# A change to a kernel

A Trainium2 kernel in raw Bass. Each change is traced through the code before it is run; then its result is given, and at the end why.

## The inputs

From the reference program:

~~~python
kernel_name = 'mk_adj_resnorm_d2_adj_512_899bd4'
~~~

The reference program's inputs, by name, type and shape:

~~~text
x: float32 [32, 512, 512]
adj: float32 [512, 512]
L0_gnn_weight: float32 [512, 512]
L0_gnn_bias: float32 [512]
L1_gnn_w_qkv: float32 [512, 1536]
L1_gnn_w_proj: float32 [512, 512]
L1_gnn_b_proj: float32 [512]
L1_gnn_ln_gamma: float32 [512]
L1_gnn_ln_beta: float32 [512]
~~~

## The kernel

This version passes the check below. Parts that the changes do not touch are left out, as marked.

~~~python
from contextlib import ExitStack
import concourse.bass as bass
from concourse import mybir
F32 = mybir.dt.float32
F32R = mybir.dt.float32r
BF16 = mybir.dt.bfloat16
ALU = mybir.AluOpType
ACT = mybir.ActivationFunctionType
P = 128
EPS = 1e-5
MASKED = -1.0e30
def graph_layers(nc, x, adj, w0, b0, wqkv, wproj, bproj, gamma, beta, out):
    B, N, D = x.shape
    T = N // P
    HEAD = 64
# ... lines 16 to 22 stand in the diff
        return m.rearrange("(t p) d -> p t d", p=P)
    def f32(ap):
        return ap.bitcast(F32)
    with ExitStack() as whole:
        def keep(name, shape, dt):
            return whole.enter_context(nc.sbuf_tensor(name, shape, dt))
        w_hi = keep("w_hi", [P, 4, T, D], F32R)
        w_lo = keep("w_lo", [P, 4, T, D], F32R)
        mask_bias = keep("mask_bias", [P, T, N], BF16)
        ident = keep("ident", [P, P], F32)
# ... lines 33 to 39 stand in the diff
                return first.enter_context(nc.sbuf_tensor(name, shape, dt))
            def sem(name):
                return first.enter_context(nc.semaphore(name))
            adjt_hi = sb("adjt_hi", [P, T, N], F32R)
            adjt_lo = sb("adjt_lo", [P, T, N], F32R)
# ... lines 45 to 50 stand in the diff
            x_lo = sb("x_lo", [P, T, D], F32R)
            yt_hi = sb("yt_hi", [P, T, N], F32R)
# ... lines 53 to 58 stand in the diff
            mean_var = sb("mean_var", [P, T, 2], F32)
            var_eps = sb("var_eps", [P, T], F32)
# ... lines 61 to 72 left out
            sources = [rows(adj), rows(w0)] + [rows(wqkv[:, i * D:(i + 1) * D]) for i in range(3)] + [rows(wproj)]
            parts = [None, (w0_hi[:], w0_lo[:])] + [(w_hi[:, i], w_lo[:, i]) for i in range(4)]
            with nc.Block() as block:
                @block.sync
                def _(sp):
                    for c in range(6):
                        if c == 3:
                            sp.wait_ge(adj_turned, T)
                            sp.wait_ge(mask_made, 1)
                        elif c > 3:
                            sp.wait_ge(lo_made, c - 3)
                        sp.dma_start(stage[c % 3][:], sources[c]).then_inc(chunk_in[c % 3], 16)
                    for row, src in ((b0_row[:, 0, :], b0), (bproj_row[:], bproj), (gamma_row[:], gamma),
                                     (beta_row[:], beta)):
                        sp.dma_start(row, src.partition_broadcast(P)).then_inc(rows_in, 16)
                    sp.wait_ge(rows_in, 64)
# ... lines 89 to 96 left out
                def _(pe):
                    pe.wait_ge(ident_made, 2)
                    pe.wait_ge(chunk_in[0], 16)
                    for m in range(T):
                        for n in range(T):
                            last = pe.transpose(psum[m][:, n * P:(n + 1) * P], stage[0][:, n, m * P:(m + 1) * P],
                                                ident[:])
                        last.then_inc(adj_turned, 1)
                @block.scalar
                def _(act):
                    for m in range(T):
                        act.wait_ge(adj_turned, m + 1)
                        act.activation(adjt_hi[:, m, :], psum[m][:], ACT.Copy).then_inc(adjt_hi_made, 1)
                    for c in range(1, 6):
                        act.wait_ge(chunk_in[c % 3], 16 * (c // 3 + 1))
                        act.activation(parts[c][0], stage[c % 3][:], ACT.Copy).then_inc(hi_made, 1)
                @block.vector
                def _(dve):
# ... lines 115 to 117 left out
                    for m in range(T):
                        dve.wait_ge(adjt_hi_made, m + 1)
                        dve.tensor_tensor(adjt_lo[:, m, :], psum[m][:], f32(adjt_hi[:, m, :]), ALU.subtract)\
                            .then_inc(adjt_lo_made, 1)
                    for c in range(1, 6):
                        dve.wait_ge(hi_made, c)
                        dve.tensor_tensor(parts[c][1], stage[c % 3][:], f32(parts[c][0]), ALU.subtract)\
# ... lines 125 to 137 left out
            shift_made = sem("shift_made")
            u_made = sem("u_made")
# ... lines 140 to 146 stand in the diff
            with nc.Block() as block:
                @block.sync
                def _(sp):
                    def store_ut(b, j):
                        cols = slice(j * P, (j + 1) * P)
# ... lines 152 to 160 stand in the diff
                    def batch(b, first=False, last=False):
                        if not last:
                            load_x(b + 1)
                        if not first:
# ... lines 165 to 172 stand in the diff
                        batch(b)
# ... lines 174 to 184 stand in the diff
                            pool.wait_ge(res_made, b * 4)
                        pool.tensor_tensor(xb[:], x_in[:], b0_row[:].to_broadcast((P, T, D)), ALU.add)\
                            .then_inc(xb_made, 1)
                        for j in range(T):
# ... lines 189 to 194 stand in the diff
                @block.tensor
                def _(pe):
                    def y(b, j, first=False):
                        bank = yz_bank[j]
                        if not first:
                            pe.wait_ge(res_made, b * 4 + (j - 3))
                        n = 0
                        for a, c in ((x_hi, adjt_hi), (x_hi, adjt_lo), (x_lo, adjt_hi)):
                            if j == 0 and c is adjt_hi:
                                pe.wait_ge(xhi_made if a is x_hi else xlo_made, b * 4 + 4)
                            for m in range(T):
                                last = pe.matmul(bank[:], a[:, m, j * P:(j + 1) * P], c[:, m, :],
                                                 start=n == 0, stop=n == 11)
                                n += 1
                        last.then_inc(yz_done, 1)
                    def z(b, j):
                        bank = yz_bank[j]
                        for m in range(T):
                            if j == 0:
                                pe.wait_ge(ylo_made, b * 4 + (m + 1))
                            for i, (a, c) in enumerate(((yt_hi, w0_hi), (yt_hi, w0_lo), (yt_lo, w0_hi))):
                                last = pe.matmul(bank[:], a[:, m, j * P:(j + 1) * P], c[:, m, :],
                                                 start=m == 0 and i == 0, stop=m == 3 and i == 2)
                        last.then_inc(yz_done, 1)
                    def turn(b, j, free=True):
                        pe.wait_ge(u_made, b * 4 + (j + 1))
                        if free:
                            pe.wait_ge(utlo_made, b * 4 + (j - 1))
                        for d in range(T):
                            last = pe.transpose(turn_bank[j % 2][:, d * P:(d + 1) * P], u[:, j, d * P:(d + 1) * P],
                                                ident[:])
                        last.then_inc(u_turned, 1)
                    def batch(b, first=False):
# ... lines 228 to 240 left out
                        turn(b, 1, free=not first)
                    batch(0, first=True)
                    with pe.Fori(1, B, 1) as b:
                        batch(b)
                    turn(B - 1, 2)
                    turn(B - 1, 3)
                @block.scalar
                def _(act):
                    def x_hi_part(b):
                        act.wait_ge(x_loaded, b * 16 + 16)
                        for m in range(T):
                            act.activation(x_hi[:, m, :], x_in[:, m, :], ACT.Copy).then_inc(xhi_made, 1)
                    def y_hi_part(b, j):
                        act.wait_ge(yz_done, b * 8 + (j + 1))
                        act.activation(yt_hi[:, j, :], yz_bank[j][:], ACT.Copy).then_inc(yhi_made, 1)
                    def normalise(b, j):
                        act.wait_ge(shift_made, b * 4 + (j + 1))
                        act.activation(u[:, j, :], res[:, j % 2, :], ACT.Identity, bias=shift[:, j:j + 1],
                                       scale=rstd[:, j:j + 1]).then_inc(u_made, 1)
                    def ut_hi_part(b, j):
                        act.wait_ge(u_turned, b * 4 + (j + 1))
                        if not (isinstance(b, int) and b == 0):
                            act.wait_ge(ut_stored[j], b * 32)
                        act.activation(ut_hi[:, :, j * P:(j + 1) * P],
                                       turn_bank[j % 2][:].rearrange("p (d n) -> p d n", d=T), ACT.Copy)\
                            .then_inc(uthi_made, 1)
                    def batch(b, first=False, last=False):
                        for j in range(T):
                            y_hi_part(b, j)
                            if not first and j < 2:
                                ut_hi_part(b - 1, j + 2)
# ... lines 272 to 278 stand in the diff
                        ut_hi_part(b, 0)
                        normalise(b, 2)
# ... lines 281 to 283 left out
                    batch(0, first=True)
                    batch(1)
                    with act.Fori(2, B - 1, 1) as b:
                        batch(b)
                    batch(B - 1, last=True)
                    ut_hi_part(B - 1, 2)
                    ut_hi_part(B - 1, 3)
                @block.vector
                def _(dve):
                    def x_lo_part(b, m):
                        dve.wait_ge(xhi_made, b * 4 + (m + 1))
                        dve.tensor_tensor(x_lo[:, m, :], x_in[:, m, :], f32(x_hi[:, m, :]), ALU.subtract)\
                            .then_inc(xlo_made, 1)
                    def y_lo_part(b, j):
                        dve.wait_ge(yhi_made, b * 4 + (j + 1))
                        dve.tensor_tensor(yt_lo[:, j, :], yz_bank[j][:], f32(yt_hi[:, j, :]), ALU.subtract)\
                            .then_inc(ylo_made, 1)
                    def row_stats(b, j, free=True):
# ... lines 302 to 304 left out
                        if free:
                            dve.wait_ge(u_made, b * 4 + (j - 1))
                        dve.tensor_tensor(res[:, j % 2, :], yz_bank[j][:], xb[:, j, :], ALU.add)\
# ... lines 308 to 316 left out
                    def row_shift(b, j):
                        dve.wait_ge(rstd_made, b * 4 + (j + 1))
                        dve.tensor_scalar(shift[:, j:j + 1], mean_var[:, j, 0:1], rstd[:, j:j + 1], -1.0,
                                          ALU.mult, ALU.mult).then_inc(shift_made, 1)
                    def ut_lo_part(b, j):
                        dve.wait_ge(uthi_made, b * 4 + (j + 1))
                        cols = slice(j * P, (j + 1) * P)
                        dve.tensor_tensor(ut_lo[:, :, cols], turn_bank[j % 2][:].rearrange("p (d n) -> p d n", d=T),
                                          f32(ut_hi[:, :, cols]), ALU.subtract).then_inc(utlo_made, 1)
                    def batch(b, first=False, last=False):
# ... lines 327 to 343 left out
                        row_shift(b, 2)
                        row_stats(b, 3)
                        ut_lo_part(b, 1)
                        row_shift(b, 3)
                    for m in range(T):
                        x_lo_part(0, m)
                    batch(0, first=True)
                    with dve.Fori(1, B - 1, 1) as b:
                        batch(b)
                    batch(B - 1, last=True)
                    ut_lo_part(B - 1, 2)
                    ut_lo_part(B - 1, 3)
        with ExitStack() as second:
            def sb(name, shape, dt):
                return second.enter_context(nc.sbuf_tensor(name, shape, dt))
            def sem(name):
                return second.enter_context(nc.semaphore(name))
            xt_hi = sb("xt_hi", [P, T, N], F32R)
            xt_lo = sb("xt_lo", [P, T, N], F32R)
            q_hi = sb("q_hi", [P, PAIRS, N], F32R)
            q_lo = sb("q_lo", [P, PAIRS, N], F32R)
            k_hi = sb("k_hi", [P, PAIRS, N], F32R)
            k_lo = sb("k_lo", [P, PAIRS, N], F32R)
            v = sb("v", [P, T, 2 * PAIRS, 2, HEAD], F32R)
            probs = sb("probs", [P, 2, 2, N], F32)
            pt_hi = sb("pt_hi", [P, 2, T, N], F32R)
            pt_lo = sb("pt_lo", [P, 2, T, N], F32R)
            ot_hi = sb("ot_hi", [P, PAIRS, N], F32R)
            ot_lo = sb("ot_lo", [P, PAIRS, N], F32R)
# ... lines 373 to 378 stand in the diff
            stats = sb("o_stats", [P, T, 2, 6], F32)
            mean_var = sb("o_mean_var", [P, T, 2, 2], F32)
# ... lines 381 to 383 left out
            s_bank, t_bank, o_bank, g_bank = psum[0:2], psum[2:4], psum[4:6], psum[6:8]
            STEPS = PAIRS * T
# ... lines 386 to 395 left out
            ot_half = sem("ot_half")
            ot_summed = sem("ot_summed")
# ... lines 398 to 406 stand in the diff
            mean_made = [sem(f"o_mean_made{i}") for i in range(2)]
            eps_added = [sem(f"o_eps_added{i}") for i in range(2)]
            rstd_made = [sem(f"o_rstd_made{i}") for i in range(2)]
            shift_made = sem("o_shift_made")
# ... lines 411 to 449 stand in the diff
                    def normalise(b, k):
                        pool.wait_ge(inv_made, b * STEPS + (k + 1))
                        strip, rest = slice(0, STRIP), slice(STRIP, N)
                        pool.tensor_tensor(probs[:, k % 2, 0, strip], probs[:, k % 2, 0, strip],
                                           inv_sums[:, k % 4, 0:1].to_broadcast((P, STRIP)), ALU.mult)
                        for a, cols in ((0, rest), (1, slice(0, N))):
                            pool.tensor_scalar(probs[:, k % 2, a, cols], probs[:, k % 2, a, cols],
                                               inv_sums[:, k % 4, a:a + 1], 0.0, ALU.mult, ALU.add)\
                                .then_inc(probs_made, 1)
                    def power(b, n, i):
# ... lines 460 to 483 stand in the diff
                        batch(b)
                    batch(B - 1, more=False)
                    batch(B, attend=False)
                @block.tensor
                def _(pe):
# ... lines 489 to 495 stand in the diff
                                pe.wait_ge(max_found, b * 32 + (2 * k + a - 1))
                        for i, (l, r) in enumerate(parts):
                            for a in range(2):
                                h = slice(a * HEAD, (a + 1) * HEAD)
                                last = pe.matmul(s_bank[a][:], l[h, pair, n * P:(n + 1) * P], r[h, pair, :],
                                                 start=i == 0, stop=i == 2)
                                if i == 2:
                                    last.then_inc(scores_made, 1)
                    def turn(b, k):
                        for a in range(2):
                            pe.wait_ge(probs_made, b * 32 + (2 * k + a + 1))
                            if not (isinstance(b, int) and b * STEPS + k == 0):
                                pe.wait_ge(ptlo_made, b * 32 + (2 * k + a - 1))
                            for m in range(T):
                                last = pe.transpose(t_bank[a][:, m * P:(m + 1) * P],
                                                    probs[:, k % 2, a, m * P:(m + 1) * P], ident[:])
                            last.then_inc(probs_turned, 1)
                    def attend_v(b, p):
                        for a in range(2):
# ... lines 515 to 521 stand in the diff
                                w = v[:, m, 2 * p + a, :, :].rearrange("p s d -> p (s d)")
                                pe.matmul(o_bank[a][:], w, pt_hi[:, a, m, :], start=m == 0, stop=False)
                                last = pe.matmul(o_bank[a][:], w, pt_lo[:, a, m, :], start=False, stop=m == T - 1)
                            last.then_inc(pv_done, 1)
                    def qk_matmuls(b, first, count, begin=False):
                        for g in range(first, first + count):
                            i, (m, s) = g // 12, divmod(g % 12, 3)
                            if g == 0:
# ... lines 530 to 538 stand in the diff
                            a, c = ((w_hi, xt_hi), (w_hi, xt_lo), (w_lo, xt_hi))[s]
# ... lines 540 to 593 stand in the diff
                        for a in range(2):
# ... lines 595 to 598 left out
                    def pt_hi_part(b, k):
                        n = k % T
                        for a in range(2):
                            act.wait_ge(probs_turned, b * 32 + (2 * k + a + 1))
                            act.activation(pt_hi[:, a, :, n * P:(n + 1) * P],
# ... lines 604 to 616 stand in the diff
                            act.wait_ge(otlo_made, b * 4 + p)
                        act.activation(ot[0:HEAD, :], o_bank[0][HEAD:P, :], ACT.Copy).then_inc(ot_half, 1)
                        act.wait_ge(pv_done, b * 8 + (2 * p + 2))
# ... lines 620 to 656 stand in the diff
                    with act.Fori(1, B - 1, 1) as b:
                        batch(b)
                    batch(B - 1, more=False)
                    batch(B, attend=False)
                @block.vector
                def _(dve):
                    def masked_max(b, k, waited=False):
                        if not waited:
                            dve.wait_ge(scores_made, b * 32 + (2 * k + 2))
                        for a in range(2):
                            dve.tensor_tensor_reduce(probs[:, k % 2, a, :], s_bank[a][:], mask_bias[:, k % T, :],
                                                     -SCALE, 3.0e38, ALU.add, ALU.min,
# ... lines 669 to 672 left out
                    def pt_lo_part(b, k, scores_too):
                        cols = slice(k % T * P, (k % T + 1) * P)
                        for a in range(2):
                            dve.wait_ge(pthi_made, b * 32 + (2 * k + a + 1))
                            if a == 1 and scores_too:
                                dve.wait_ge(scores_made, b * 32 + (2 * k + 6))
# ... lines 679 to 692 stand in the diff
                            h = slice(a * HEAD, (a + 1) * HEAD)
                            dve.tensor_tensor(ot[h, :], o_bank[a][h, :], ot[h, :], ALU.add).then_inc(ot_summed, 1)
                    def ot_lo_part(b, p):
                        dve.wait_ge(othi_made, b * 4 + (p + 1))
                        dve.tensor_tensor(ot_lo[:, p, :], ot[:], f32(ot_hi[:, p, :]), ALU.subtract)\
                            .then_inc(otlo_made, 1)
                    def statistics(b, n, i, rows_of):
# ... lines 700 to 704 left out
                        dve.tensor_scalar(var_eps[:, n, i:i + 1], mean_var[:, n, i, 1:2], EPS, None, ALU.add)\
                            .then_inc(eps_added[i], 1)
                    def row_shift(b, n):
                        dve.wait_ge(rstd_made[1], b * 4 + (n - 3))
                        dve.tensor_scalar(shift[:, n:n + 1], mean_var[:, n, 1, 0:1], rstd[:, n, 1:2], -1.0,
# ... lines 710 to 718 stand in the diff
                        if not (isinstance(b, int) and b == 1 and n == 0):
                            dve.wait_ge(y_made, b * 4 + (n - 4))
                        dve.scalar_tensor_tensor(out=t[:], in0=o[:, n, :], scalar=mean_var[:, n, 0, 0:1],
                                                 in1=gamma_row[:], op0=ALU.subtract, op1=ALU.mult)\
                            .then_inc(gamma_done, 1)
                        dve.wait_ge(rstd_made[0], b * 4 + (n - 3))
                        dve.wait_ge(gamma_done, b * 4 + (n - 3))
                        dve.scalar_tensor_tensor(out=t[:], in0=t[:], scalar=rstd[:, n, 0:1], in1=o[:, n, :],
                                                 op0=ALU.mult, op1=ALU.add).then_inc(o_added, 1)
# ... lines 728 to 773 stand in the diff
                    batch(0, last_part=False)
                    batch(1)
                    with dve.Fori(2, B - 1, 1) as b:
                        batch(b)
                    batch(B - 1, more=False)
                    batch(B, attend=False)
_INS = ["x", "adj", "L0_gnn_weight", "L0_gnn_bias", "L1_gnn_w_qkv", "L1_gnn_w_proj", "L1_gnn_b_proj",
        "L1_gnn_ln_gamma", "L1_gnn_ln_beta"]
def kernel(**inputs):
# ... lines 783 to 788 left out
    for name in _INS:
        a = _np.ascontiguousarray(inputs[name])
        arrays[f"in_{name}_dram"] = a
        args.append(nc.dram_tensor(f"in_{name}_dram", a.shape, _mybir.dt.from_np(a.dtype), kind="ExternalInput").ap())
    shape = arrays["in_x_dram"].shape
    out = nc.dram_tensor("out_0_dram", shape, _mybir.dt.float32, kind="ExternalOutput").ap()
# ... lines 795 to 797 left out
~~~

## The check

Each version is built for the chip and then run in the instruction-level simulator with its race detector on. The run must end, and the outputs must be finite and agree with the reference within bounds. A version can fail by a data race, a semaphore race, a deadlock, NaN or inf, wrong values, a read of memory that it has not written, or a refusal by the build. The simulator fills memory that was never written with NaN and refuses most reads of bytes that still belong to an earlier tile.

## Change 1, to the kernel above

~~~diff
--- before.py
+++ after.py
@@ -16,7 +16,7 @@
     PAIRS = D // (2 * HEAD)
     SCALE = float(HEAD) ** -0.5
     assert N == 512 and D == 512 and T == 4 and PAIRS == 4
-    u_dram = nc.dram_tensor("u_rows", [B, N, D], F32, kind="Internal").ap()
+    ub_dram = nc.dram_tensor("u_beta_rows", [B, N, D], F32, kind="Internal").ap()
     uth_dram = nc.dram_tensor("ut_hi", [B, T, P, T, P], F32, kind="Internal").ap()
     utl_dram = nc.dram_tensor("ut_lo", [B, T, P, T, P], F32, kind="Internal").ap()
     def rows(m):
@@ -33,7 +33,6 @@
         half_neg = keep("half_neg", [P, 1], F32)
         bproj_row = keep("bproj_row", [P, D], F32)
         gamma_row = keep("gamma_row", [P, D], F32)
-        beta_row = keep("beta_row", [P, D], F32)
         psum = [whole.enter_context(nc.psum_tensor(f"bank{i}", [P, 512], F32)) for i in range(8)]
         with ExitStack() as first:
             def sb(name, shape, dt):
@@ -45,6 +44,7 @@
             w0_hi = sb("w0_hi", [P, T, D], F32R)
             w0_lo = sb("w0_lo", [P, T, D], F32R)
             b0_row = sb("b0_row", [P, 1, D], F32)
+            beta_row = sb("beta_row", [P, D], F32)
             x_in = sb("x_in", [P, T, D], F32)
             xb = sb("xb", [P, T, D], F32)
             x_hi = sb("x_hi", [P, T, D], F32R)
@@ -53,6 +53,7 @@
             yt_lo = sb("yt_lo", [P, T, N], F32R)
             res = sb("res", [P, 2, D], F32)
             u = sb("u", [P, T, D], F32)
+            ub = sb("ub", [P, T, D], F32)
             ut_hi = sb("ut_hi_sb", [P, T, N], F32R)
             ut_lo = sb("ut_lo_sb", [P, T, N], F32R)
             stats = sb("stats", [P, T, 6], F32)
@@ -140,7 +141,8 @@
             u_turned = sem("u_turned")
             uthi_made = sem("uthi_made")
             utlo_made = sem("utlo_made")
-            u_stored = sem("u_stored")
+            ub_made = sem("ub_made")
+            ub_stored = sem("ub_stored")
             ut_stored = [sem(f"ut_stored{j}") for j in range(T)]
             yz_bank = psum[0:4]
             turn_bank = psum[4:6]
@@ -152,9 +154,9 @@
                         sp.wait_ge(utlo_made, b * 4 + (j + 1))
                         sp.dma_start(uth_dram[b, j], f32(ut_hi[:, :, cols])).then_inc(ut_stored[j], 16)
                         sp.dma_start(utl_dram[b, j], f32(ut_lo[:, :, cols])).then_inc(ut_stored[j], 16)
-                    def store_u(b):
-                        sp.wait_ge(u_made, b * 4 + 4)
-                        sp.dma_start(rows(u_dram[b]), u[:]).then_inc(u_stored, 16)
+                    def store_ub(b):
+                        sp.wait_ge(ub_made, b * 4 + 4)
+                        sp.dma_start(rows(ub_dram[b]), ub[:]).then_inc(ub_stored, 16)
                     def load_x(b):
                         sp.wait_ge(xb_made, b)
                         sp.dma_start(x_in[:], rows(x[b])).then_inc(x_loaded, 16)
@@ -165,8 +167,8 @@
                             store_ut(b - 1, 2)
                             store_ut(b - 1, 3)
                         store_ut(b, 0)
-                        store_u(b)
                         store_ut(b, 1)
+                        store_ub(b)
                     sp.dma_start(x_in[:], rows(x[0])).then_inc(x_loaded, 16)
                     batch(0, first=True)
                     with sp.Fori(1, B - 1, 1) as b:
@@ -174,11 +176,16 @@
                     batch(B - 1, last=True)
                     store_ut(B - 1, 2)
                     store_ut(B - 1, 3)
-                    sp.wait_ge(u_stored, 16 * B)
+                    sp.wait_ge(ub_stored, 16 * B)
                     for j in range(T):
                         sp.wait_ge(ut_stored[j], 32 * B)
                 @block.gpsimd
                 def _(pool):
+                    def add_beta(b, j, first):
+                        pool.wait_ge(u_made, b * 4 + (j + 1))
+                        if j == 0 and not first:
+                            pool.wait_ge(ub_stored, b * 16)
+                        pool.tensor_tensor(ub[:, j, :], u[:, j, :], beta_row[:], ALU.add).then_inc(ub_made, 1)
                     def batch(b, first=False):
                         pool.wait_ge(xlo_made, b * 4 + 4)
                         if not first:
@@ -189,6 +196,9 @@
                             pool.wait_ge(eps_added, b * 4 + (j + 1))
                             pool.tensor_tensor(rstd[:, j:j + 1], var_eps[:, j:j + 1], half_neg[:], ALU.pow)\
                                 .then_inc(rstd_made, 1)
+                            if j > 0:
+                                add_beta(b, j - 1, first)
+                        add_beta(b, T - 1, first)
                     batch(0, first=True)
                     with pool.Fori(1, B, 1) as b:
                         batch(b)
@@ -272,7 +282,7 @@
                         if not last:
                             x_hi_part(b + 1)
                         if not first:
-                            act.wait_ge(u_stored, b * 16)
+                            act.wait_ge(ub_made, b * 4)
                             act.wait_ge(u_turned, b * 4)
                         normalise(b, 0)
                         normalise(b, 1)
@@ -373,6 +383,7 @@
             ot = sb("ot", [P, N], F32)
             o = sb("o", [P, T, D], F32)
             t = sb("t", [P, D], F32)
+            ub = sb("ub_row", [P, D], F32)
             bias_row = sb("bias_row", [P, 4, 2], F32)
             sums = sb("sums", [P, 4, 2], F32)
             inv_sums = sb("inv_sums", [P, 4, 2], F32)
@@ -398,9 +409,12 @@
             othi_made = sem("othi_made")
             otlo_made = sem("otlo_made")
             xt_loaded = sem("xt_loaded")
-            qkv_done = sem("qkv_done")
-            qkvhi_made = sem("qkvhi_made")
-            qkvlo_made = sem("qkvlo_made")
+            qk_done = sem("qk_done")
+            qkhi_made = sem("qkhi_made")
+            qklo_made = sem("qklo_made")
+            v_done = sem("v_done")
+            vhi_made = sem("vhi_made")
+            vlo_made = sem("vlo_made")
             proj_done = sem("proj_done")
             o_made = sem("o_made")
             stats_made = [sem(f"o_stats_made{i}") for i in range(2)]
@@ -411,39 +425,47 @@
             gamma_done = sem("gamma_done")
             o_added = sem("o_added")
             u_loaded = sem("u_loaded")
-            beta_done = sem("beta_done")
             u_added = sem("u_added")
             y_made = sem("y_made")
             y_stored = sem("y_stored")
-            QK = 2 * PAIRS
-            unit_step = [4 + (12 * (i + 1) + 7) // 8 - 1 for i in range(QK)]
-            LN_STEP = [4, 7, 11, 14]
-            assert LN_STEP[-1] + 2 == STEPS
-            def row_at(k):
-                return LN_STEP.index(k) if k in LN_STEP else None
+            O_STEP = [4, 5, 6, 7]
+            LN_STEP = [7, 9, 11, 13]
+            assert LN_STEP[-1] + 2 < STEPS
+            def row_at(k, steps):
+                return steps.index(k) if k in steps else None
+            def output_at(b, k, j):
+                if j == 2 and k == 6:
+                    return None
+                if k % T == j or (j == 2 and k == 7):
+                    return (b - 1, PAIRS - 1) if k < T else (b, k // T - 1)
+                return None
             with nc.Block() as block:
                 @block.sync
                 def _(sp):
                     def load_xt(b, first=False):
                         if not first:
-                            sp.wait_ge(qkv_done, b * 12)
+                            sp.wait_ge(v_done, b * 4)
                         for j in range(T):
                             cols = slice(j * P, (j + 1) * P)
                             sp.dma_start(f32(xt_hi[:, :, cols]), uth_dram[b, j]).then_inc(xt_loaded, 16)
                             sp.dma_start(f32(xt_lo[:, :, cols]), utl_dram[b, j]).then_inc(xt_loaded, 16)
-                    def finish(b):
+                    def load_ub(b, n):
+                        sp.dma_start(ub[:], ub_dram[b - 1, n * P:(n + 1) * P, :]).then_inc(u_loaded, 16)
+                    def finish(b, last=False):
                         for n in range(T):
-                            sp.wait_ge(o_added, b * 4 + (n - 3))
-                            sp.dma_start(o[:, n, :], u_dram[b - 1, n * P:(n + 1) * P, :]).then_inc(u_loaded, 16)
+                            if not (last and n == T - 1):
+                                sp.wait_ge(u_added, b * 4 + (n - 3))
+                                load_ub(b + (n + 1) // T, (n + 1) % T)
                             sp.wait_ge(y_made, b * 4 + (n - 3))
                             sp.dma_start(out[b - 1, n * P:(n + 1) * P, :], o[:, n, :]).then_inc(y_stored, 16)
                     load_xt(0, first=True)
+                    load_ub(1, 0)
                     load_xt(1)
                     with sp.Fori(1, B - 1, 1) as b:
                         load_xt(b + 1)
                         finish(b)
                     finish(B - 1)
-                    finish(B)
+                    finish(B, last=True)
                     sp.wait_ge(y_stored, 64 * B)
                 @block.gpsimd
                 def _(pool):
@@ -460,24 +482,20 @@
                         pool.wait_ge(eps_added[i], b * 4 + (n - 3))
                         pool.tensor_tensor(rstd[:, n, i:i + 1], var_eps[:, n, i:i + 1], half_neg[:], ALU.pow)\
                             .then_inc(rstd_made[i], 1)
-                    def add_u_beta(b, n):
+                    def add_ub(b, n):
                         pool.wait_ge(u_loaded, b * 64 + 16 * (n - 3))
-                        pool.tensor_tensor(o[:, n, :], o[:, n, :], beta_row[:], ALU.add).then_inc(beta_done, 1)
                         pool.wait_ge(o_added, b * 4 + (n - 3))
-                        pool.wait_ge(beta_done, b * 4 + (n - 3))
-                        pool.tensor_tensor(t[:], t[:], o[:, n, :], ALU.add).then_inc(u_added, 1)
+                        pool.tensor_tensor(t[:], t[:], ub[:], ALU.add).then_inc(u_added, 1)
                     def batch(b, attend=True, last_part=True, more=True):
                         for k in range(STEPS):
+                            if last_part and row_at(k - 2, LN_STEP) is not None:
+                                power(b, row_at(k - 2, LN_STEP), 1)
                             if attend and (k + 1 < STEPS or more):
                                 normalise(b, k + 1)
-                            if last_part and k < T:
-                                power(b, k, 0)
-                            if last_part and row_at(k - 1) is not None:
-                                add_u_beta(b, row_at(k - 1))
-                            if last_part and row_at(k - 2) is not None:
-                                power(b, row_at(k - 2), 1)
-                        if last_part:
-                            power(b, T - 1, 1)
+                            if last_part and row_at(k - 1, LN_STEP) is not None:
+                                add_ub(b, row_at(k - 1, LN_STEP))
+                            if last_part and row_at(k, O_STEP) is not None:
+                                power(b, row_at(k, O_STEP), 0)
                     normalise(0, 0)
                     batch(0, last_part=False)
                     with pool.Fori(1, B - 1, 1) as b:
@@ -489,7 +507,7 @@
                     def scores(b, k):
                         pair, n = k // T % PAIRS, k % T
                         if n == 0:
-                            pe.wait_ge(qkvlo_made, (b + k // STEPS) * 12 + (2 * pair + 2))
+                            pe.wait_ge(qklo_made, (b + k // STEPS) * 8 + (2 * pair + 2))
                         parts = ((q_hi, k_hi), (q_hi, k_lo), (q_lo, k_hi))
                         for a in range(2):
                             if not (isinstance(b, int) and b * STEPS + k == 0):
@@ -515,7 +533,7 @@
                             pe.wait_ge(ptlo_made, b * 32 + (8 * p + 7 + a))
                             if a == 0:
                                 if p == 0:
-                                    pe.wait_ge(qkvlo_made, b * 12 + 12)
+                                    pe.wait_ge(vlo_made, b * 4 + 4)
                                 if not (isinstance(b, int) and b * PAIRS + p == 0):
                                     pe.wait_ge(ot_summed, b * 8 + 2 * p)
                             for m in range(T):
@@ -530,9 +548,9 @@
                                 pe.wait_ge(xt_loaded, b * 128 + 128)
                             if g % 12 == 0:
                                 if i >= 2:
-                                    pe.wait_ge(qkvlo_made, b * 12 + (i - 1))
+                                    pe.wait_ge(qklo_made, b * 8 + (i - 1))
                                 elif not begin and isinstance(b, int) and b == 1:
-                                    pe.wait_ge(qkvlo_made, 11 + i)
+                                    pe.wait_ge(vlo_made, 3 + i)
                                 elif not begin:
                                     pe.wait_ge(o_made, b * 4 + (i - 5))
                             pair, w = i // 2, i % 2
@@ -540,54 +558,59 @@
                             last = pe.matmul(g_bank[i % 2][:], a[:, w, m, pair * P:(pair + 1) * P], c[:, m, :],
                                              start=g % 12 == 0, stop=g % 12 == 11)
                             if g % 12 == 11:
-                                last.then_inc(qkv_done, 1)
-                    def v_unit(b, n):
-                        pe.wait_ge(qkvlo_made, b * 12 + (7 + n))
-                        for m in range(T):
-                            for s, (a, c) in enumerate(((xt_hi, w_hi), (xt_hi, w_lo), (xt_lo, w_hi))):
-                                last = pe.matmul(g_bank[n % 2][:], a[:, m, n * P:(n + 1) * P], c[:, 2, m, :],
-                                                 start=m == 0 and s == 0, stop=m == 3 and s == 2)
-                        last.then_inc(qkv_done, 1)
-                    def project(b, n):
-                        if n < 2:
-                            if isinstance(b, int) and b == B:
-                                pe.wait_ge(o_made, 4 * (B - 1) + n - 1)
-                            else:
-                                pe.wait_ge(qkvlo_made, b * 12 + (11 + n))
-                        else:
-                            pe.wait_ge(o_made, b * 4 + (n - 5))
-                        for p in range(PAIRS):
-                            if n == 0 and p == PAIRS - 1:
-                                pe.wait_ge(otlo_made, b * 4)
-                            for s, (a, c) in enumerate(((ot_hi, w_hi), (ot_hi, w_lo), (ot_lo, w_hi))):
-                                last = pe.matmul(g_bank[n % 2][:], a[:, p, n * P:(n + 1) * P], c[:, 3, p, :],
-                                                 start=p == 0 and s == 0, stop=p == 3 and s == 2)
-                        last.then_inc(proj_done, 1)
+                                last.then_inc(qk_done, 1)
+                    def v_matmuls(b, first, count):
+                        for g in range(first, first + count):
+                            n, (m, s) = g // 12, divmod(g % 12, 3)
+                            if g % 12 == 0:
+                                if n < 2:
+                                    pe.wait_ge(qklo_made, b * 8 + (7 + n))
+                                else:
+                                    pe.wait_ge(vlo_made, b * 4 + (n - 1))
+                            a, c = ((xt_hi, w_hi), (xt_hi, w_lo), (xt_lo, w_hi))[s]
+                            last = pe.matmul(g_bank[n % 2][:], a[:, m, n * P:(n + 1) * P], c[:, 2, m, :],
+                                             start=g % 12 == 0, stop=g % 12 == 11)
+                            if g % 12 == 11:
+                                last.then_inc(v_done, 1)
+                    def project(b, first, count):
+                        for g in range(first, first + count):
+                            n, (p, s) = g // 12, divmod(g % 12, 3)
+                            if g % 12 == 0:
+                                if n >= 2:
+                                    pe.wait_ge(o_made, b * 4 + (n - 5))
+                                elif isinstance(b, int) and b == B:
+                                    pe.wait_ge(o_made, 4 * (B - 1) + n - 1)
+                                else:
+                                    pe.wait_ge(vlo_made, b * 4 + (3 + n))
+                            if n == 0 and s == 0 and p >= PAIRS - 2:
+                                pe.wait_ge(otlo_made, b * 4 + (p - 3))
+                            a, c = ((ot_hi, w_hi), (ot_hi, w_lo), (ot_lo, w_hi))[s]
+                            last = pe.matmul(g_bank[n % 2][:], a[:, p, n * P:(n + 1) * P], c[:, 3, p, :],
+                                             start=g % 12 == 0, stop=g % 12 == 11)
+                            if g % 12 == 11:
+                                last.then_inc(proj_done, 1)
                     def batch(b, last_part=True, more=True):
                         for k in range(STEPS):
                             turn(b, k)
                             if k + 2 < STEPS or more:
                                 scores(b, k + 2)
-                            if k < T and last_part:
-                                project(b, k)
-                            if k >= T and more:
-                                qk_matmuls(b + 1, 8 * (k - T), 8)
-                            if k % T == T - 1:
-                                attend_v(b, k // T)
-                        if more:
-                            for n in range(T):
-                                v_unit(b + 1, n)
+                            group, part = divmod(k, T)
+                            if part == T - 1:
+                                attend_v(b, group)
+                            elif group == 0:
+                                v_matmuls(b, 16 * part, 16)
+                            elif group == 1 and last_part:
+                                project(b, 16 * part, 16)
+                            elif group >= 2 and more:
+                                qk_matmuls(b + 1, 48 * (group - 2) + 16 * part, 16)
                     qk_matmuls(0, 0, 96, begin=True)
-                    for n in range(T):
-                        v_unit(0, n)
                     scores(0, 0)
                     scores(0, 1)
                     batch(0, last_part=False)
                     with pe.Fori(1, B - 1, 1) as b:
                         batch(b)
                     batch(B - 1, more=False)
-                    for n in range(T):
-                        project(B, n)
+                    project(B, 0, 48)
                 @block.scalar
                 def _(act):
                     def exponent(b, k):
@@ -604,13 +627,13 @@
                                            t_bank[a][:].rearrange("p (m n) -> p m n", m=T), ACT.Copy)\
                                 .then_inc(pthi_made, 1)
                     def qk_hi_part(b, i):
-                        act.wait_ge(qkv_done, b * 12 + (i + 1))
+                        act.wait_ge(qk_done, b * 8 + (i + 1))
                         act.activation((q_hi, k_hi)[i % 2][:, i // 2, :], g_bank[i % 2][:], ACT.Copy)\
-                            .then_inc(qkvhi_made, 1)
+                            .then_inc(qkhi_made, 1)
                     def v_hi_part(b, n):
-                        act.wait_ge(qkv_done, b * 12 + (n + 9))
+                        act.wait_ge(v_done, b * 4 + (n + 1))
                         act.activation(v[:, n, :, 0, :], g_bank[n % 2][:].rearrange("p (h d) -> p h d", d=HEAD),
-                                       ACT.Copy).then_inc(qkvhi_made, 1)
+                                       ACT.Copy).then_inc(vhi_made, 1)
                     def ot_halves(b, p):
                         act.wait_ge(pv_done, b * 8 + (2 * p + 1))
                         if not (isinstance(b, int) and b * PAIRS + p == 0):
@@ -620,37 +643,35 @@
                         act.activation(ot[HEAD:P, :], o_bank[1][0:HEAD, :], ACT.Copy).then_inc(ot_half, 1)
                     def ot_hi_part(b, p):
                         act.wait_ge(ot_summed, b * 8 + (2 * p + 2))
+                        if p == 0 and not (isinstance(b, int) and b == 0):
+                            act.wait_ge(proj_done, b * 4)
                         act.activation(ot_hi[:, p, :], ot[:], ACT.Copy).then_inc(othi_made, 1)
                     def result(b, n):
                         act.wait_ge(shift_made, b * 4 + (n - 3))
                         act.activation(o[:, n, :], t[:], ACT.Identity, bias=shift[:, n:n + 1],
                                        scale=rstd[:, n, 1:2]).then_inc(y_made, 1)
+                    def unit_hi(b, k, i, more):
+                        if k // T == 0:
+                            v_hi_part(b, i)
+                        elif k // T >= 2 and more:
+                            qk_hi_part(b + 1, (k // T - 2) * 4 + i)
                     def batch(b, attend=True, last_part=True, more=True):
                         for k in range(STEPS):
+                            if attend and k % T == 3:
+                                unit_hi(b, k, 3, more)
                             if attend:
                                 pt_hi_part(b, k)
-                            if last_part and row_at(k - 3) is not None:
-                                result(b, row_at(k - 3))
+                            if last_part and row_at(k - 2, LN_STEP) is not None:
+                                result(b, row_at(k - 2, LN_STEP))
                             if attend and (k + 2 < STEPS or more):
                                 exponent(b, k + 2)
-                            if attend and k % T == 0 and k > 0:
-                                ot_halves(b, k // T - 1)
-                            if attend and k % T == 1 and k > T:
-                                ot_hi_part(b, k // T - 1)
-                            if attend and more and k in unit_step:
-                                qk_hi_part(b + 1, unit_step.index(k))
-                        if attend:
-                            ot_halves(b, PAIRS - 1)
-                            ot_hi_part(b, PAIRS - 1)
-                        if last_part:
-                            result(b, T - 1)
-                        if attend and more:
-                            for n in range(T):
-                                v_hi_part(b + 1, n)
-                    for i in range(QK):
+                            for j, stage_of in ((0, ot_halves), (2, ot_hi_part)):
+                                if output_at(b, k, j) and (last_part if k < T else attend):
+                                    stage_of(*output_at(b, k, j))
+                            if attend and k % T < 3:
+                                unit_hi(b, k, k % T, more)
+                    for i in range(2 * PAIRS):
                         qk_hi_part(0, i)
-                    for n in range(T):
-                        v_hi_part(0, n)
                     exponent(0, 0)
                     exponent(0, 1)
                     batch(0, last_part=False)
@@ -679,14 +700,14 @@
                             dve.tensor_tensor(pt_lo[:, a, :, cols], t_bank[a][:].rearrange("p (m n) -> p m n", m=T),
                                               f32(pt_hi[:, a, :, cols]), ALU.subtract).then_inc(ptlo_made, 1)
                     def qk_lo_part(b, i):
-                        dve.wait_ge(qkvhi_made, b * 12 + (i + 1))
+                        dve.wait_ge(qkhi_made, b * 8 + (i + 1))
                         hi, lo = ((q_hi, q_lo), (k_hi, k_lo))[i % 2]
                         dve.tensor_tensor(lo[:, i // 2, :], g_bank[i % 2][:], f32(hi[:, i // 2, :]), ALU.subtract)\
-                            .then_inc(qkvlo_made, 1)
+                            .then_inc(qklo_made, 1)
                     def v_lo_part(b, n):
-                        dve.wait_ge(qkvhi_made, b * 12 + (n + 9))
+                        dve.wait_ge(vhi_made, b * 4 + (n + 1))
                         dve.tensor_tensor(v[:, n, :, 1, :], g_bank[n % 2][:].rearrange("p (h d) -> p h d", d=HEAD),
-                                          f32(v[:, n, :, 0, :]), ALU.subtract).then_inc(qkvlo_made, 1)
+                                          f32(v[:, n, :, 0, :]), ALU.subtract).then_inc(vlo_made, 1)
                     def ot_sum(b, p):
                         for a in range(2):
                             dve.wait_ge(ot_half, b * 8 + (2 * p + a + 1))
@@ -710,9 +731,10 @@
                                           ALU.mult, ALU.mult).then_inc(shift_made, 1)
                     def add_bproj(b, n):
                         dve.wait_ge(proj_done, b * 4 + (n - 3))
-                        if not (isinstance(b, int) and b == 1):
-                            dve.wait_ge(y_stored, b * 64 + 16 * (n - 7))
+                        if n == 0 and not (isinstance(b, int) and b == 1):
+                            dve.wait_ge(y_stored, b * 64 - 64)
                         dve.tensor_tensor(o[:, n, :], g_bank[n % 2][:], bproj_row[:], ALU.add).then_inc(o_made, 1)
+                    def first_statistics(b, n):
                         dve.wait_ge(o_made, b * 4 + (n - 3))
                         statistics(b, n, 0, o[:, n, :])
                     def add_layernorm(b, n):
@@ -728,46 +750,41 @@
                     def last_statistics(b, n):
                         dve.wait_ge(u_added, b * 4 + (n - 3))
                         statistics(b, n, 1, t[:])
+                    def unit_lo(b, k, i, more):
+                        if k // T == 0:
+                            v_lo_part(b, i)
+                        elif k // T >= 2 and more:
+                            qk_lo_part(b + 1, (k // T - 2) * 4 + i)
                     def batch(b, attend=True, last_part=True, more=True):
                         for k in range(STEPS):
                             ahead = attend and (k + 2 < STEPS or more)
                             if attend and (k + 1 < STEPS or more):
                                 inverse(b, k + 1)
-                            if attend and more and k - 1 in unit_step:
-                                qk_lo_part(b + 1, unit_step.index(k - 1))
+                            if attend and k % T in (1, 2, 3):
+                                unit_lo(b, k, (0, 1, 3)[k % T - 1], more)
+                            if last_part and k == O_STEP[3]:
+                                add_bproj(b, 3)
                             if attend:
                                 pt_lo_part(b, k, ahead)
-                            if last_part and row_at(k - 3) is not None:
-                                row_shift(b, row_at(k - 3))
+                            if last_part and row_at(k - 2, LN_STEP) is not None:
+                                row_shift(b, row_at(k - 2, LN_STEP))
                             if ahead:
                                 masked_max(b, k + 2, waited=True)
-                            if last_part and k < T:
-                                add_bproj(b, k)
-                            if last_part and row_at(k) is not None:
-                                add_layernorm(b, row_at(k))
-                            if last_part and row_at(k - 2) is not None:
-                                last_statistics(b, row_at(k - 2))
-                            if attend and k % T == 1 and k > T:
-                                ot_sum(b, k // T - 1)
-                            if attend and k % T == 2 and k > T:
-                                ot_lo_part(b, k // T - 1)
-                        if attend and more:
-                            qk_lo_part(b + 1, QK - 1)
-                        if attend:
-                            ot_sum(b, PAIRS - 1)
-                        if last_part:
-                            last_statistics(b, T - 1)
-                        if attend:
-                            ot_lo_part(b, PAIRS - 1)
-                        if last_part:
-                            row_shift(b, T - 1)
-                        if attend and more:
-                            for n in range(T):
-                                v_lo_part(b + 1, n)
-                    for i in range(QK):
+                            for j, stage_of in ((1, ot_sum), (2, ot_lo_part)):
+                                if output_at(b, k, j) and (last_part if k < T else attend):
+                                    stage_of(*output_at(b, k, j))
+                            if attend and k % T == 2:
+                                unit_lo(b, k, 2, more)
+                            if last_part and row_at(k, O_STEP) is not None:
+                                if k != O_STEP[3]:
+                                    add_bproj(b, row_at(k, O_STEP))
+                                first_statistics(b, row_at(k, O_STEP))
+                            if last_part and row_at(k - 1, LN_STEP) is not None:
+                                last_statistics(b, row_at(k - 1, LN_STEP))
+                            if last_part and row_at(k, LN_STEP) is not None:
+                                add_layernorm(b, row_at(k, LN_STEP))
+                    for i in range(2 * PAIRS):
                         qk_lo_part(0, i)
-                    for n in range(T):
-                        v_lo_part(0, n)
                     masked_max(0, 0)
                     masked_max(0, 1)
                     inverse(0, 0)
~~~

### Trace

1. The hunks in order.
 - `u_dram` becomes `ub_dram`.
 - `beta_row` moves from `keep` to the first scope. A first-scope `ub` [P,T,D] is added.
 - `u_stored` gives way to `ub_made` and `ub_stored`. `store_ub` follows `store_ut(b, 1)`.
 - Pool gets `add_beta`. ScalarE waits on `ub_made`.
 - Second scope: a one-row `ub`. The `qkv_*` semaphores split into `qk_*` and `v_*`. `beta_done` goes.
 - New step tables `O_STEP`, `LN_STEP` and `output_at`.
 - SP prefetches `ub`. Pool uses `add_ub`.
 - PE spreads `v_matmuls`, `project` and `qk_matmuls` over `g_bank`. ScalarE and VectorE are rescheduled to match.

2. Space, second scope.
 - Kept: 32768·2 + 4096 + 512 + 4 + 2048·2 = 74244.
 - Scope: xt 16384, q/k 32768, v 16384, probs 8192, pt 32768, ot_hi/lo 16384, ot 2048, o 8192, t 2048, ub 2048 = 137216.
 - The sum is 211460, plus about 350 of visible small tiles, against about 212,800. The old sum is identical, since `beta_row` left as `ub` came.
 - First scope: 74244 + 122880 = 197124 plus small tiles. A separate three-buffer `stage` (24576) would already have overflowed the old version (213508), so it is not additional in full. Its declaration is left out. The visible total fits.

3. Phase 1: who orders `ub`?
 - `add_beta` waits `u_made, b*4 + (j + 1)` before reading u row j, and for j=0, b>0 waits `ub_stored, b*16`. b=1 waits 16, which is exactly the one store of batch 0.
 - `store_ub` waits `ub_made, b*4 + 4`.
 - `u` is overwritten by `normalise(b, 0)` after `ub_made, b*4` and `u_turned, b*4`, which cover both remaining readers. The old DMA reader is gone.
 - `beta_row` is written by the setup DMA, with `sp.wait_ge(rows_in, 64)`, before this block.

4. Can Pool now block the chain? At j=1 it makes rstd 1, then waits for u row 0. That needs `shift` 0, hence rstd 0, already issued. At j=3 it makes rstd 3, then waits for u row 2; VectorE issues `row_shift(b, 2)` before `row_stats(b, 3)`. The last add needs u row 3, whose rstd is already issued. SP reaches `load_x(b+1)` after `store_ub(b-1)`, which needs ScalarE's and Pool's previous batch. No cycle appears in the printed lines; some VectorE lines are left out.

5. SP, second block.
 - `load_ub(1, 0)` gives `u_loaded` 16. Row (b,n) gives 64(b-1)+16(n+1) = 64b+16(n-3), which is `add_ub`'s wait.
 - Each next load follows `u_added, b*4 + (n - 3)`, so the single buffer is free and only one load is in flight.
 - n=3 loads (b+1, 0); `last` skips it for B.
 - The Trainium skill's DMA page warns that two in-flight DMAs sharing a semaphore can meet a partial wait. `y_stored, b*64 - 64` is the full total issued so far (b=2: 64), so it is exact.

6. g_bank reuse.
 - `v` units 0,1 wait `qklo_made` 8b+7 and 8b+8, the qk units 6,7 that last held the banks. Units 2,3 wait `vlo_made` 4b+1, 4b+2.
 - `project` rows 0,1 wait `vlo_made` 4b+3, 4b+4. Rows 2,3 wait `o_made` 4b-3, 4b-2.
 - `qk(b+1)` units 0,1 wait `o_made` (b+1)*4-5 = 4b-1 and 4b, being rows 2 and 3. For batch 1 they wait `vlo_made` 3 and 4, since nothing was projected.
 - `project(B)` waits `o_made` 4(B-1)-1 and 4(B-1). All agree.

7. Do the partial units deadlock? Trip k=1: PE runs g 16..31, and g=24 needs v unit 0's low part. ScalarE makes its high part at the end of k=0; VectorE makes the low part in k=1 before `pt_lo_part`. Trip k=2: g=36 needs unit 1's low part, made by VectorE at k=2 after ScalarE's k=1. Unit 3: ScalarE at the start of k=3, VectorE at k=3 before `pt_lo_part(3)`, and `attend_v(b, 0)` needs `vlo_made` 4b+4 after that. Scores k+2 precede each unit on PE, so VectorE's `scores_made` wait is met. Groups 2 and 3 repeat the pattern.

8. Are q, k, v or xt overwritten early? Unit 6 (q, pair 3) finishes at g=83, PE k=14; the last pair-3 scores (step 15) are issued at k=13. The skill states MATMULs complete in program order, so `qk_done` covers them. Units 0..3 touch pairs 0,1, last scored at k=5. `v_hi_part` waits `v_done` behind `attend_v(b-1, 3)`. `load_xt(b+1)` waits `v_done` 4(b+1), behind all qk and v reads of xt(b).

9. Attention output.
 - `output_at`: halves at k=0,4,8,12; sum at 1,5,9,13; hi/lo at 2,7,10,14. k=6 returns None and k=7 gives (b, 0).
 - ot: halves at k=8 wait `otlo_made` 4b+1, made at k=7.
 - `ot_hi[:, 0]` of b overwrites what `project(b)` reads; it waits `proj_done, b*4`, met at PE k=6. That needs only `o_made` row 1 from VectorE k=5, not anything later in k=7.
 - Is `project` p=0,1 read unwaited? Their low parts precede, on VectorE, the `ptlo_made` count that `turn(b, 4)` waited for; p=2,3 wait 4b-1 and 4b.
 - `attend_v(b, 1)` at k=7 needs `ot_summed` 8b+2 from k=5.

10. Layernorm, row 0.
 - `add_bproj` k=4, first power k=4, `add_layernorm` k=7, `add_ub` k=8, last statistics k=8, power at the start of k=9, shift then result k=9, row 1's layernorm at the end of k=9 waiting `y_made` of row 0.
 - Pool k=8 issues `normalise(9)` first, whose inverse is at the start of VectorE k=8. Pool k=9 puts the power before `normalise(10)`, and VectorE's k=8 statistics do not need the latter.
 - Row 3: layernorm 13, add 14, result 15, inside the 16 steps.
 - `add_bproj(b, 3)` at k=7 precedes `pt_lo_part`, feeding PE k=8, g=12.

11. Ends. Batch 0 has `last_part=False`, so no projection or output for -1; `ot_hi_part(0, 0)` skips its wait. Batch B-1 still runs v and attention, and no qk. Batch B runs halves, sum and hi/lo of (B-1, 3) at k=0,1,2, then rows at 4..15, matching `project(B, 0, 48)`. SP's `finish(B, last=True)` matches the counts.

12. Operands: the new Pool adds use SBUF float32 only; no PSUM operand reaches Pool. Adding beta to u earlier changes only rounding. The riskiest new access is the early overwrite of `ot_hi[:, 0]`, closed by `act.wait_ge(proj_done, b * 4)`. No fault was found, so a pass is forecast; residual doubt lies in left-out lines and the long schedule.

Verdict before the run: it passes the check (chance of passing: 85 in 100).

### Result

The version passed the check.

## Why change 1 passed

A near version failed with a semaphore race:

~~~text
SemaphoreRace: DVE (I-4892) waits for semaphore $170 y_stored >= 48, which can be met by SP (I-1162) (incremented it to 48) and also by SP (I-1170) (incremented it to 64): on hardware the wait may pass after either.
~~~

From that version to this one:

~~~diff
--- before.py
+++ after.py
@@ -732,6 +732,6 @@
                     def add_bproj(b, n):
                         dve.wait_ge(proj_done, b * 4 + (n - 3))
-                        if not (isinstance(b, int) and b == 1):
-                            dve.wait_ge(y_stored, b * 64 + 16 * (n - 7))
+                        if n == 0 and not (isinstance(b, int) and b == 1):
+                            dve.wait_ge(y_stored, b * 64 - 64)
                         dve.tensor_tensor(o[:, n, :], g_bank[n % 2][:], bproj_row[:], ALU.add).then_inc(o_made, 1)
                     def first_statistics(b, n):
~~~

The easiest place to break is reuse of `o` through `y_stored`. The near version waited per row, `b * 64 + 16 * (n - 7)`: for b=2 that is 16, 32, 48, 64. The message names the wait `>= 48`, likely n=2. SP issues the stores of rows 2 and 3 after `y_made`, and nothing makes row 3's store await row 2's completion. In the new `finish`, `load_ub` for row 3 is issued before the store of row 2, so row 3's chain does not run behind that store. Both stores can be in flight, and the increments to 48 and to 64 can each meet the wait.

The passing version waits once, at n=0, for `b * 64 - 64`. That is the total of all earlier stores, so no subset of them meets it. The next store needs `y_made` of batch b row 0, which depends on the `add_bproj` behind the wait, so no later increment can help.

The old kernel had the per-row wait too. There SP issued each row's `u_dram` load after the previous row's store, and the row's result needed that load. Queue order alone does not order the two completions, and the Trainium skill's DMA page says completion is not FIFO per issuing engine; what satisfied the checker there is not shown. The deciding rule, one wait met by different increments with nothing to order them, comes from the message; the DMA page warns of the same sharing.

The trace in hindsight. The forecast was right. Step 5 decided it: it found `y_stored, b*64 - 64` to be the full total issued so far, 64 for b=2, and cited the shared-semaphore warning. It did not say why batch b's own row 0 store cannot add to the count; that store waits `y_made`, which follows the guarded `add_bproj`. Step 12 instead called the overwrite of `ot_hi[:, 0]` the riskiest access; its guard is real. One side remark in step 12 is wrong: adding beta to u earlier does not change even the rounding, since the old Pool code also formed u plus beta in float32 first and then added that sum to `t`. This does not touch the verdict. The space totals in step 2 and the first-block order in step 4 rested partly on left-out lines; the pass settles the build and the simulated run. Chip behaviour is not run.

To carry over. When loads and stores on one queue are reordered, recheck each wait on a partial count of a semaphore shared by several DMAs: an increment that the wait does not count is harmless if it is ordered either after the increments it counts or behind that wait.
